# A change to a kernel

A Trainium2 kernel in Tile for eight cores. Each change is traced through the code before it is run; then its result is given, and at the end why.

## The inputs

From the reference program:

~~~python
kernel_name = 'mk_metaformer_d1_conv_nchw96_r2_35d614'
~~~

The reference program's inputs, by name, type and shape, before any split over the cores:

~~~text
x: bfloat16 [4, 48, 128, 128]
L0_conv_w_pc: bfloat16 [12, 12, 3, 3]
L0_conv_w_in: bfloat16 [254, 48, 1, 1]
L0_conv_fft_w: bfloat16 [254, 1, 1, 8, 5]
L0_conv_w_out: bfloat16 [48, 127, 1, 1]
L0_ffn_W1: bfloat16 [192, 48]
L0_ffn_b1: bfloat16 [192]
L0_ffn_W2: bfloat16 [48, 192]
L0_ffn_b2: bfloat16 [48]
~~~

## The kernel

This version passes the check below. Lines that stand in the diff are not repeated here, as marked.

~~~python
import numpy as np
import concourse.bass as bass
from concourse import mybir
from concourse.libnrt import PhysicalAddress, logical_to_physical_core_id
from concourse.replica_groups import get_dma_mask_from_physical
ACT = mybir.ActivationFunctionType
ALU = mybir.AluOpType
AX = mybir.AxisListType
F32, F16, BF16, U16 = mybir.dt.float32, mybir.dt.float16, mybir.dt.bfloat16, mybir.dt.uint16
NODE = 128
MAGIC = float(2**31)
GS = 16.0
def input_shard_spec():
    return {"x": (("core_a", "core_b"), None, None, None)}
def _basis():
    n = np.arange(8)
    B, idx, seen = [], [], set()
    for k1 in range(8):
        for k2 in range(8):
            if (k1, k2) in seen:
                continue
            m = ((-k1) % 8, (-k2) % 8)
            seen |= {(k1, k2), m}
            ph = 2 * np.pi * (k1 * n[:, None] + k2 * n[None, :]) / 8
            kk = (k1, k2) if k2 <= 4 else m
            c, s = np.cos(ph).ravel(), np.sin(ph).ravel()
            B.append(c / np.linalg.norm(c))
            idx.append(kk)
            if m != (k1, k2):
                B.append(s / np.linalg.norm(s))
                idx.append(kk)
    return np.array(B), idx
def _constants():
    B, idx = _basis()
    F = np.zeros((8, 2, 8, 2, 64))
    for p in range(2):
        F[:, p, :, p, :] = B.T.reshape(8, 8, 64)
    F = F.reshape(128, 128)
    G = F.T * GS
    sel = np.zeros((128, 128))
    for f, (a, b) in enumerate(idx):
        for p in range(2):
            if b in (0, 4):
                sel[a * 5 + b, p * 64 + f] += 0.5 / GS
                sel[((-a) % 8) * 5 + b, p * 64 + f] += 0.5 / GS
            else:
                sel[a * 5 + b, p * 64 + f] += 1.0 / GS
    C = 48 * np.eye(48) - 1
    Cm = np.zeros((128, 96))
# ... lines 50 to 58 stand in the diff
    V, S, P, T = nc.vector, nc.scalar, nc.gpsimd, nc.tensor
    cdata = _constants()
    cdram = nc.inline_tensor(cdata, name="kconst")
    mk = np.zeros((2, 128, 2), np.float32)
# ... lines 63 to 74 stand in the diff
                              mybir.DependencyInfo(mybir.DependencyClass.NoSync, mybir.DependencyReason.DATA),
                              reason="accumulation groups of one bank in turn")
        pid = nc.sync.partition_id()
# ... lines 78 to 398 stand in the diff
~~~

## The check

Each version is built for the chip and then run in the instruction-level simulator with its race detector on. The run must end, and the outputs must be finite and agree with the reference within bounds. A version can fail by a data race, a semaphore race, a deadlock, NaN or inf, wrong values, a read of memory that it has not written, or a refusal by the build. The simulator fills memory that was never written with NaN and refuses most reads of bytes that still belong to an earlier tile. Tile gives a tile its slot at its first write; tiles of one tag take their slots in the order in which the code first writes them, while other ready work may be reordered; a deadlock over slots is found when the kernel is built.

## Change 1, to the kernel above

~~~diff
--- before.py
+++ after.py
@@ -50,9 +50,12 @@
     Cm[0:48, 0:48] = C
     Cm[64:112, 48:96] = C
     msk = np.zeros((128, 8))
-    for p in range(96):
-        msk[p, p // 12] = 1
-    return np.concatenate([np.eye(128), F, G, sel, Cm, msk], axis=1).astype(np.float16)
+    ex = np.zeros((128, 128))
+    for e in range(2):
+        for k in range(48):
+            msk[e * 64 + k, e * 4 + k // 12] = 1
+            ex[k % 12, e * 64 + k] = 1
+    return np.concatenate([Cm, np.eye(128), ex, msk, F, G, sel], axis=1).astype(np.float16)
 def kernel(tc, ins, outs):
     nc = tc.nc
     x, out = ins["x"], outs[0]
@@ -63,12 +66,13 @@
     mk[1, 112:, 0] = 1.0
     mk[0, :16, 1] = 1.0
     mdram = nc.inline_tensor(mk, name="kmask")
+    zdram = nc.inline_tensor(np.zeros((16, 2048), np.float32), name="kzero")
     with (
         tc.sbuf_pool(name="persist", bufs=1) as pp,
         tc.sbuf_pool(name="work", bufs=2) as wp,
         tc.psum_pool(name="ps", bufs=1) as ps,
     ):
-        def bank(tag, bufs):
+        def bank():
             return ps.tile([128, 512], F32, name="bank", tag="bank", bufs=8)
         def after(later, earlier):
             tc.add_manual_dep(later.ins, earlier.ins.name,
@@ -78,321 +82,349 @@
         half = nc.sync.snap(pid % 2)
         xr = pp.tile([128, 4, 8, 8, 16], BF16, name="xr")
         xs = pp.tile([128, 4, 8, 8, 16], BF16, name="xs")
-        xh = pp.tile([128, 8, 8, 16], BF16, name="xh")
+        xh = pp.tile([48, 8, 8, 16], BF16, name="xh")
         masks = pp.tile([128, 2], F32, name="masks")
-        V.memset(xh[0:48], 0.0)
-        zdram = nc.inline_tensor(np.zeros((16, 2048), np.float32), name="kzero")
+        cs = pp.tile([128, cdata.shape[1]], F16, name="cs")
+        V.memset(xh[:], 0.0)
+        NC1 = 96 + 128 + 128 + 8
+        nc.scalar.dma_start(out=cs[:, 0:NC1], in_=cdram[:, 0:NC1])
         for p in (48, 112):
             nc.scalar.dma_start(out=xr[p:p + 16].rearrange("p q r w c -> p (q r w c)").bitcast(F32), in_=zdram[:, :])
-        cs = pp.tile([128, cdata.shape[1]], F16, name="cs")
-        nc.scalar.dma_start(out=cs[:], in_=cdram[:, :])
-        for q in range(4):
+        xv = x[0, :, bass.ds(half * 64, 64), :].rearrange("c (q s r) w -> c q s (r w)", q=4, s=2)
+        for q0, q1 in ((0, 1), (1, 2), (2, 4)):
             for s in range(2):
-                nc.sync.dma_start(
-                    out=xr[s * 64:s * 64 + 48, q],
-                    in_=x[0, :, bass.ds(half * 64 + (s * 32 + q * 8), 8), :].rearrange("c r (w k) -> c r w k", k=16),
-                )
+                nc.sync.dma_start(out=xr[s * 64:s * 64 + 48, q0:q1].rearrange("p q r w c -> p q (r w c)"),
+                                  in_=xv[:, q0:q1, s])
         for r in (0, 7):
-            nc.sync.dma_start(out=xh[0:48, :, r, :],
+            nc.sync.dma_start(out=xh[:, :, r, :],
                               in_=x[0, :, bass.ds(64 - half, 1), :].rearrange("c r (w k) -> c (r w) k", k=16))
         nc.sync.dma_start(out=masks[:], in_=mdram[bass.ds(half, 1), :, :].rearrange("o p k -> (o p) k"))
-        o = 0
-        I = cs[:, 0:128]
-        Fm = cs[:, 128:256]
-        Gm = cs[:, 256:384]
-        Sel = cs[:, 384:512]
-        Cm = cs[:, 512:608]
-        Msk = cs[:, 608:616]
-        wi = pp.tile([128, 2, 2, 64], BF16, name="wi")
+        Cm, I, Ex, Msk = cs[:, 0:96], cs[:, 96:224], cs[:, 224:352], cs[:, 352:360]
+        Fm, Gm, Sel = cs[:, 360:488], cs[:, 488:616], cs[:, 616:744]
+        wi = pp.tile([128, 2, 48], BF16, name="wi")
         fw = pp.tile([128, 2, 40], BF16, name="fw")
         wo = pp.tile([48, 128], BF16, name="wo")
-        w1a = pp.tile([128, 2, 64], BF16, name="w1a")
-        w1c = pp.tile([64, 2, 64], BF16, name="w1c")
-        w2 = pp.tile([48, 256], BF16, name="w2")
+        w1a = pp.tile([128, 48], BF16, name="w1a")
+        w1c = pp.tile([64, 48], BF16, name="w1c")
+        w2 = pp.tile([48, 192], BF16, name="w2")
         wpc = pp.tile([12, 12, 9], BF16, name="wpc")
-        bias = pp.tile([128, 3], BF16, name="bias")
-        for t in (wi, wo, w1a, w1c):
-            P.memset(t[:], 0.0)
-        V.memset(bias[:], 0.0)
+        b1r = pp.tile([1, 192], BF16, name="b1r")
+        b2r = pp.tile([1, 48], BF16, name="b2r")
+        P.memset(wo[:, 96:128], 0.0)
         w_in, fft, w_out = ins["L0_conv_w_in"], ins["L0_conv_fft_w"], ins["L0_conv_w_out"]
         W1, b1, W2, b2 = ins["L0_ffn_W1"], ins["L0_ffn_b1"], ins["L0_ffn_W2"], ins["L0_ffn_b2"]
         w_in2 = w_in[:, :, :, :].rearrange("o c a b -> o (c a b)")
         fft2 = fft[:, :, :, :, :].rearrange("o a b r c -> o (a b r c)")
         nc.scalar.dma_start(out=wpc[:], in_=ins["L0_conv_w_pc"][:, :, :, :].rearrange("o i a b -> o i (a b)"))
+        nc.scalar.dma_start(out=cs[:, NC1:], in_=cdram[:, NC1:])
         for h in range(2):
-            nc.scalar.dma_start(out=wi[:, h, 0, 0:48], in_=w_in2[126 * h:126 * h + 128, :])
-            nc.scalar.dma_start(out=wi[:, h, 1, 0:48], in_=w_in2[126 * h:126 * h + 128, :])
-            nc.scalar.dma_start(out=fw[:, h, :], in_=fft2[126 * h:126 * h + 128, :])
+            nc.gpsimd.dma_start(out=wi[:, h, :], in_=w_in2[126 * h:126 * h + 128, :])
+            nc.gpsimd.dma_start(out=fw[:, h, :], in_=fft2[126 * h:126 * h + 128, :])
         nc.scalar.dma_start(out=wo[:, 0:127], in_=w_out[:, :, :, :].rearrange("o c a b -> o (c a b)"))
-        for d in range(2):
-            nc.sync.dma_start(out=w1a[:, d, 0:48], in_=W1[0:128, :])
-            nc.sync.dma_start(out=w1c[:, d, 0:48], in_=W1[128:192, :])
-            nc.sync.dma_start(out=bias[d * 64:d * 64 + 64, 1:2], in_=b1[128:192].rearrange("(p o) -> p o", o=1))
-            nc.sync.dma_start(out=bias[d * 64:d * 64 + 48, 2:3], in_=b2[0:48].rearrange("(p o) -> p o", o=1))
-        nc.sync.dma_start(out=bias[:, 0:1], in_=b1[0:128].rearrange("(p o) -> p o", o=1))
-        nc.sync.dma_start(out=w2[:, 0:192], in_=W2[:, :])
-        nc.sync.dma_start(out=w2[:, 192:256], in_=W2[:, 128:192])
+        nc.scalar.dma_start(out=w1a[:], in_=W1[0:128, :])
+        nc.scalar.dma_start(out=w1c[:], in_=W1[128:192, :])
+        nc.scalar.dma_start(out=w2[:], in_=W2[:, :])
+        nc.scalar.dma_start(out=b1r[:], in_=b1[:].rearrange("(o p) -> o p", o=1))
+        nc.scalar.dma_start(out=b2r[:], in_=b2[:].rearrange("(o p) -> o p", o=1))
         def quant(dst, src):
             V.tensor_scalar(out=dst.bitcast(U16), in0=src.bitcast(U16), scalar1=MAGIC, scalar2=MAGIC,
                             op0=ALU.add, op1=ALU.subtract)
-        wblk = pp.tile([96, 9, 8, 12], F16, name="wblk")
-        wpx = pp.tile([12, 9, 8, 12], BF16, name="wpx")
-        V.tensor_copy(out=wpx[:], in_=wpc[:].rearrange("o i t -> o t i").unsqueeze(2).to_broadcast([12, 9, 8, 12]))
-        wp_ps = bank("m", 2)
-        for t in range(9):
-            T.matmul(wp_ps[0:96, t * 12:(t + 1) * 12],
-                     lhsT=wpx[:, t].rearrange("o g i -> o (g i)"),
-                     rhs=I[0:12, 0:12], start=True, stop=True)
-        V.tensor_tensor(
-            out=wblk[:],
-            in0=wp_ps[0:96, 0:108].rearrange("p (t o) -> p t o", o=12).unsqueeze(2).to_broadcast([96, 9, 8, 12]),
-            in1=Msk[0:96, :].unsqueeze(1).unsqueeze(3).to_broadcast([96, 9, 8, 12]), op=ALU.mult)
+        xt = pp.tile([128, 4, 8, 2, 64], F16, name="xt")
+        xt12 = pp.tile([128, 960], F16, name="xt12")
+        P.memset(xt[:, :, :, :, 48:64], 0.0)
+        x12 = xt12[:].rearrange("p (w g c) -> p w g c", w=8, g=10)
+        ss = pp.tile([128, 80], F32, name="ss1")
+        rst = pp.tile([128, 80], F32, name="rst1")
+        neghalf = pp.tile([128, 16], F32, name="neghalf")
+        eps1 = pp.tile([128, 1], F32, name="eps1")
+        dummy = pp.tile([128, 2], F32, name="dummy")
+        V.memset(eps1[:], 2304.0e-6)
+        V.memset(neghalf[:], -0.5)
+        S.activation(out=dummy[:, 0:1], in_=eps1[:], func=ACT.Sqrt)
+        def rstd1(k):
+            S.activation(out=rst[:, k], in_=ss[:, k], func=ACT.Sqrt, bias=eps1[:], scale=1.0 / 48)
+            V.reciprocal(out=rst[:, k], in_=rst[:, k])
+        def ln1(q):
+            V.tensor_copy(out=xs[:, q].rearrange("p w r c -> p r w c"), in_=xr[:, q])
+            dps = []
+            for w0 in (0, 4):
+                dp = bank()
+                dps.append(dp)
+                for j in range(4):
+                    T.matmul(dp[:, j * 96:(j + 1) * 96], lhsT=xs[:, q, w0 + j].rearrange("p r c -> p (r c)"), rhs=Cm,
+                             start=True, stop=True)
+                k0 = q * 16 + w0 * 2
+                sq = wp.tile([128, 384], F32, name="sq", bufs=4)
+                S.activation(out=sq[:], in_=dp[:, 0:384], func=ACT.Square)
+                V.tensor_reduce(out=ss[:, k0:k0 + 8], in_=sq[:].rearrange("p (k c) -> p k c", c=48), axis=AX.X, op=ALU.add)
+            rstd1(slice(q * 16, q * 16 + 16))
+            for w0, dp in zip((0, 4), dps):
+                k0 = q * 16 + w0 * 2
+                d4 = dp[:, 0:384].rearrange("p (w s c) -> p w s c", w=4, s=2)
+                r4 = rst[:, k0:k0 + 8].rearrange("p (w s) -> p w s", s=2).unsqueeze(3)
+                V.tensor_tensor(out=x12[:, w0:w0 + 4, 1 + 2 * q:3 + 2 * q, :], in0=d4[:, :, :, 0:12],
+                                in1=r4.to_broadcast([128, 4, 2, 12]), op=ALU.mult)
+                V.tensor_tensor(out=xt[:, q, w0:w0 + 4, :, 12:48], in0=d4[:, :, :, 12:48],
+                                in1=r4.to_broadcast([128, 4, 2, 36]), op=ALU.mult)
+        def ln1_halo():
+            xhp = bank()
+            for w in range(8):
+                T.matmul(xhp[:, w * 48:(w + 1) * 48], lhsT=xh[:, w].rearrange("p r c -> p (r c)"), rhs=Cm[0:48, 0:48],
+                         start=True, stop=True)
+            sq = wp.tile([128, 384], F32, name="sq", bufs=4)
+            S.activation(out=sq[:], in_=xhp[:, 0:384], func=ACT.Square)
+            V.tensor_reduce(out=ss[:, 64:72], in_=sq[:].rearrange("p (w c) -> p w c", w=8), axis=AX.X, op=ALU.add)
+            rstd1(slice(64, 72))
+            for e in range(2):
+                rm = pp.tile([128, 8], F32, name=f"rm{e}")
+                V.tensor_scalar(out=rm[:], in0=rst[:, 64:72], scalar1=masks[:, e:e + 1], scalar2=None, op0=ALU.mult)
+                V.tensor_tensor(out=x12[:, :, 9 * e, :],
+                                in0=xhp[:, 0:384].rearrange("p (w c) -> p w c", w=8)[:, :, 0:12],
+                                in1=rm[:].unsqueeze(2).to_broadcast([128, 8, 12]), op=ALU.mult)
+        wblk = pp.tile([128, 9, 2, 64], F16, name="wblk")
+        P.memset(wblk[:], 0.0)
+        w12 = pp.tile([12, 9, 12], F16, name="w12")
+        def conv_weights():
+            wa = bank()
+            for t in range(9):
+                T.matmul(wa[0:12, t * 12:(t + 1) * 12], lhsT=wpc[:, :, t], rhs=I[0:12, 0:12], start=True, stop=True)
+            V.tensor_copy(out=w12[:].rearrange("p t o -> p (t o)"), in_=wa[0:12, 0:108])
+            wb = bank()
+            T.matmul(wb[:, 0:108], lhsT=Ex[0:12, :], rhs=w12[:].rearrange("p t o -> p (t o)"), start=True, stop=True)
+            for e in range(2):
+                V.tensor_tensor(
+                    out=wblk[:, :, e, 0:48].rearrange("p t (g o) -> p t g o", g=4),
+                    in0=wb[:, 0:108].rearrange("p (t o) -> p t o", o=12).unsqueeze(2).to_broadcast([128, 9, 4, 12]),
+                    in1=Msk[:, e * 4:e * 4 + 4].unsqueeze(1).unsqueeze(3).to_broadcast([128, 9, 4, 12]), op=ALU.mult)
+        XPs, cvs = [], []
+        for h in range(2):
+            XPs.append(pp.tile([128, 6, 130], F16, name=f"XP{h}"))
+            cvs.append(pp.tile([128, 8, 64], F16, name=f"cv{h}"))
+            P.memset(XPs[h][:], 0.0)
+        def conv(h):
+            XP, cv = XPs[h], cvs[h]
+            for w0 in (0, 4):
+                tp = bank()
+                prev = None
+                for j in range(4):
+                    b = (w0 + j) * 120 + (1 + 4 * h) * 12
+                    for e in range(2):
+                        rows = slice(e * 64, e * 64 + 48)
+                        c0 = j * 96
+                        own = (16, 96, 0, 80) if e == 0 else (0, 80, 48, 128)
+                        halo = (0, 16, -12, 112, 128) if e == 0 else (80, 96, 12, 0, 16)
+                        m = T.matmul(tp[rows, c0 + own[0]:c0 + own[1]], lhsT=xt12[:, b:b + 48],
+                                     rhs=I[:, own[2]:own[3]], start=True, stop=True)
+                        T.matmul(tp[rows, c0 + halo[0]:c0 + halo[1]], lhsT=xt12[:, b + halo[2]:b + halo[2] + 48],
+                                 rhs=I[:, halo[3]:halo[4]], start=True, stop=True)
+                for e in range(2):
+                    rows = slice(e * 64, e * 64 + 48)
+                    S.copy(out=XP[rows, :, 1 + w0 * 16:65 + w0 * 16].rearrange("p r (w c) -> p w r c", c=16),
+                           in_=tp[rows, 0:384].rearrange("p (w r c) -> p w r c", w=4, r=6))
+            cp = bank()
+            for t in range(9):
+                dy, dx = t // 3, t % 3
+                T.matmul(cp[:], lhsT=wblk[:, t].rearrange("p e c -> p (e c)"),
+                         rhs=XP[:, dy:dy + 4, dx:dx + 128], start=t == 0, stop=t == 8)
+            S.copy(out=cv[:].rearrange("p w (r c) -> p r w c", r=4),
+                   in_=cp[:].rearrange("p (r w c) -> p r w c", r=4, w=8))
+            tb = bank()
+            for w in range(8):
+                for e in range(2):
+                    T.matmul(tb[e * 64:e * 64 + 64, w * 48:w * 48 + 48], lhsT=cv[:, w], rhs=I[:, e * 64:e * 64 + 48],
+                             start=True, stop=True)
+            for k in range(2):
+                S.copy(out=xt[:, 2 * h + k, :, :, 0:12],
+                       in_=tb[:, 0:384].rearrange("p (w k s c) -> p k w s c", w=8, k=2, s=2)[:, k])
         WinT = pp.tile([128, 2, 2, 128], F16, name="WinT")
-        P.memset(WinT[:], 0.0)
-        wi_ps = bank("m", 2)
-        for h in range(2):
-            T.matmul(wi_ps[:, h * 128:h * 128 + 127], lhsT=wi[:, h].rearrange("p d c -> p (d c)"),
-                     rhs=I[:, h:h + 127], start=True, stop=True)
-        for d in range(2):
-            S.copy(out=WinT[d * 64:d * 64 + 64, d, :, 0:127],
-                   in_=wi_ps[d * 64:d * 64 + 64, 0:256].rearrange("p (h c) -> p h c", h=2)[:, :, 0:127])
         fwT = pp.tile([40, 2, 128], F16, name="fwT")
-        V.memset(fwT[:], 0.0)
-        fw_ps = bank("m", 2)
-        for h in range(2):
-            T.matmul(fw_ps[0:40, h * 128:h * 128 + 127], lhsT=fw[:, h, :], rhs=I[:, h:h + 127], start=True, stop=True)
-        V.tensor_copy(out=fwT[:, :, 0:127], in_=fw_ps[0:40, 0:256].rearrange("p (h c) -> p h c", h=2)[:, :, 0:127])
         Wf = pp.tile([128, 256], F32, name="Wf")
-        wf_ps = bank("m", 2)
-        T.matmul(wf_ps[:, 0:256], lhsT=Sel[0:40, :], rhs=fwT[:].rearrange("p h c -> p (h c)"), start=True, stop=True)
-        V.tensor_copy(out=Wf[:], in_=wf_ps[:, 0:256])
         woT = pp.tile([128, 2, 128], F16, name="woT")
         cwT = pp.tile([128, 48], F16, name="cwT")
-        P.memset(woT[:], 0.0)
-        wo_ps = bank("m", 2)
-        T.matmul(wo_ps[:, 0:48], lhsT=wo[:, :], rhs=I[0:48, 0:48], start=True, stop=True)
-        T.matmul(wo_ps[:, 64:112], lhsT=wo[:, :], rhs=Cm[0:48, 0:48], start=True, stop=True)
-        S.mul(out=woT[:, 0, 0:48], in_=wo_ps[:, 0:48], mul=GS)
-        S.mul(out=woT[:, 1, 64:112], in_=wo_ps[:, 0:48], mul=GS)
-        S.mul(out=cwT[:], in_=wo_ps[:, 64:112], mul=GS)
         w1r = pp.tile([128, 3, 128], F16, name="w1r")
         W1T = pp.tile([128, 3, 128], F16, name="W1T")
-        P.memset(w1r[:], 0.0)
-        w1_ps = bank("m", 2)
-        T.matmul(w1_ps[:, 0:128], lhsT=w1a[:].rearrange("p d c -> p (d c)"), rhs=I, start=True, stop=True)
-        T.matmul(w1_ps[:, 128:192], lhsT=w1c[:].rearrange("p d c -> p (d c)"), rhs=I[0:64, 0:64], start=True, stop=True)
-        for d in range(2):
-            r = slice(d * 64, d * 64 + 64)
-            V.tensor_copy(out=w1r[r, d, :], in_=w1_ps[r, 0:128])
-            V.tensor_copy(out=w1r[r, 2, d * 64:d * 64 + 64], in_=w1_ps[r, 128:192])
-        quant(W1T[:], w1r[:])
         w2r = pp.tile([128, 3, 128], F16, name="w2r")
         W2T = pp.tile([128, 3, 128], F16, name="W2T")
-        P.memset(w2r[:], 0.0)
-        w2_ps = bank("m", 2)
-        T.matmul(w2_ps[:, 0:48], lhsT=w2[:, 0:128], rhs=I[0:48, 0:48], start=True, stop=True)
-        T.matmul(w2_ps[:, 64:112], lhsT=w2[:, 128:256],
-                 rhs=I[0:48, 0:48], start=True, stop=True)
-        for d in range(2):
-            r = slice(d * 64, d * 64 + 64)
-            V.tensor_copy(out=w2r[:, d, d * 64:d * 64 + 48], in_=w2_ps[:, 0:48])
-            V.tensor_copy(out=w2r[r, 2, d * 64:d * 64 + 48], in_=w2_ps[r, 64:112])
-        quant(W2T[:], w2r[:])
         bq = pp.tile([128, 3], F32, name="bq")
         b16 = pp.tile([128, 3], F16, name="b16")
-        V.tensor_copy(out=b16[:], in_=bias[:])
-        quant(b16[:], b16[:])
-        V.tensor_copy(out=bq[:], in_=b16[:])
-        xt = pp.tile([128, 4, 8, 2, 64], F16, name="xt")
-        xt12 = pp.tile([128, 8 * 10 * 12 + 32], F16, name="xt12")
-        P.memset(xt[:, :, :, :, 48:64], 0.0)
-        P.memset(xt12[:], 0.0)
-        x12 = xt12[:, 0:960].rearrange("p (w g c) -> p w g c", w=8, g=10)
-        sq = pp.tile([128, 4, 8, 96], F32, name="sq1")
-        ss = pp.tile([128, 72], F32, name="ss1")
-        rst = pp.tile([128, 72], F32, name="rst1")
-        neghalf = pp.tile([128, 72], F32, name="neghalf")
-        V.memset(neghalf[:], -0.5)
-        V.memset(ss[:], 1.0)
-        eps1 = pp.tile([128, 1], F32, name="eps1")
-        V.memset(eps1[:], 2304.0e-6)
-        def rstd1(dst, src):
-            S.activation(out=dst, in_=src, func=ACT.Sqrt, bias=eps1[:], scale=1.0 / 48)
-            V.reciprocal(out=dst, in_=dst)
-        def rstd(dst, src, eps, n):
+        for t in (WinT, woT, w1r, w2r, fwT, b16):
+            P.memset(t[:], 0.0)
+        def weights_a():
+            wps = bank()
+            for d in range(2):
+                r = slice(d * 64, d * 64 + 48)
+                for h in range(2):
+                    T.matmul(wps[r, h * 128:h * 128 + 127], lhsT=wi[:, h, :], rhs=I[:, h:h + 127], start=True, stop=True)
+                V.tensor_copy(out=WinT[r, d, :, 0:127],
+                              in_=wps[r, 0:256].rearrange("p (h c) -> p h c", h=2)[:, :, 0:127])
+            fps = bank()
+            for h in range(2):
+                T.matmul(fps[0:40, h * 128:h * 128 + 127], lhsT=fw[:, h, :], rhs=I[:, h:h + 127], start=True, stop=True)
+            V.tensor_copy(out=fwT[:, :, 0:127], in_=fps[0:40, 0:256].rearrange("p (h c) -> p h c", h=2)[:, :, 0:127])
+            fps2 = bank()
+            T.matmul(fps2[:, 0:256], lhsT=Sel[0:40, :], rhs=fwT[:].rearrange("p h c -> p (h c)"), start=True, stop=True)
+            V.tensor_copy(out=Wf[:], in_=fps2[:, 0:256])
+        def weights_b():
+            wps = bank()
+            T.matmul(wps[:, 0:48], lhsT=wo[:, :], rhs=I[0:48, 0:48], start=True, stop=True)
+            T.matmul(wps[:, 64:112], lhsT=wo[:, :], rhs=Cm[0:48, 0:48], start=True, stop=True)
+            S.mul(out=woT[:, 0, 0:48], in_=wps[:, 0:48], mul=GS)
+            S.mul(out=woT[:, 1, 64:112], in_=wps[:, 0:48], mul=GS)
+            S.mul(out=cwT[:], in_=wps[:, 64:112], mul=GS)
+            w1p, w2p, bp = bank(), bank(), bank()
+            T.matmul(w2p[:, 0:48], lhsT=w2[:, 0:128], rhs=I[0:48, 0:48], start=True, stop=True)
+            T.matmul(bp[:, 0:1], lhsT=b1r[:, 0:128], rhs=I[0:1, 0:1], start=True, stop=True)
+            for d in range(2):
+                r, rf = slice(d * 64, d * 64 + 48), slice(d * 64, d * 64 + 64)
+                T.matmul(w1p[r, 0:128], lhsT=w1a[:], rhs=I, start=True, stop=True)
+                T.matmul(w1p[r, 128:192], lhsT=w1c[:], rhs=I[0:64, 0:64], start=True, stop=True)
+                S.copy(out=w1r[r, d, :], in_=w1p[r, 0:128])
+                S.copy(out=w1r[r, 2, d * 64:d * 64 + 64], in_=w1p[r, 128:192])
+                T.matmul(w2p[rf, 64:112], lhsT=w2[:, 128:192], rhs=I[0:48, 0:48], start=True, stop=True)
+                S.copy(out=w2r[:, d, d * 64:d * 64 + 48], in_=w2p[:, 0:48])
+                S.copy(out=w2r[rf, 2, d * 64:d * 64 + 48], in_=w2p[rf, 64:112])
+                T.matmul(bp[rf, 1:2], lhsT=b1r[:, 128:192], rhs=I[0:1, 0:1], start=True, stop=True)
+                T.matmul(bp[r, 2:3], lhsT=b2r[:, :], rhs=I[0:1, 0:1], start=True, stop=True)
+                S.copy(out=b16[r, 2:3], in_=bp[r, 2:3])
+            S.copy(out=b16[:, 0:2], in_=bp[:, 0:2])
+            quant(W1T[:], w1r[:])
+            quant(W2T[:], w2r[:])
+            quant(b16[:], b16[:])
+            V.tensor_copy(out=bq[:], in_=b16[:])
+        def rstd2(dst, src, eps, n):
             P.tensor_scalar(out=dst, in0=src, scalar1=1.0 / 48, scalar2=2304.0 * eps, op0=ALU.mult, op1=ALU.add)
             P.tensor_tensor(out=dst, in0=dst, in1=neghalf[:, 0:n], op=ALU.pow)
-        xhp = bank("m", 2)
-        for w in range(8):
-            T.matmul(xhp[:, w * 48:(w + 1) * 48], lhsT=xh[0:48, w].rearrange("p r c -> p (r c)"), rhs=Cm[0:48, 0:48],
-                     start=True, stop=True)
-        xhsq = pp.tile([128, 384], F32, name="xhsq")
-        S.activation(out=xhsq[:], in_=xhp[:, 0:384], func=ACT.Square)
-        V.tensor_reduce(out=ss[:, 64:72], in_=xhsq[:].rearrange("p (w c) -> p w c", w=8), axis=AX.X, op=ALU.add)
-        rstd1(rst[:, 64:72], ss[:, 64:72])
-        for e in range(2):
-            rm = pp.tile([128, 8], F32, name=f"rm{e}")
-            V.tensor_scalar(out=rm[:], in0=rst[:, 64:72], scalar1=masks[:, e:e + 1], scalar2=None, op0=ALU.mult)
-            V.tensor_tensor(out=x12[:, :, 9 * e, :], in0=xhp[:, 0:384].rearrange("p (w c) -> p w c", w=8)[:, :, 0:12],
-                            in1=rm[:].unsqueeze(2).to_broadcast([128, 8, 12]), op=ALU.mult)
-        for q in range(4):
-            V.tensor_copy(out=xs[:, q].rearrange("p w r c -> p r w c"), in_=xr[:, q])
+        tqs = []
+        for k in range(2):
+            tqs.append(pp.tile([128, 8, 2, 64], F16, name=f"tq{k}"))
+            P.memset(tqs[k][:, :, :, 48:64], 0.0)
+        gs = {}
+        def front(q):
+            XF = wp.tile([128, 8, 128], F16, name="XF")
+            zf = wp.tile([128, 8, 2, 256], F16, name="zf")
+            ga = wp.tile([128, 2, 8, 128], F16, name="ga")
+            g = wp.tile([128, 2, 8, 128], F16, name="g")
+            gs[q] = g
+            tq = tqs[q % 2]
             for w0 in (0, 4):
-                dp = bank("z", 2)
+                fp = bank()
                 for j in range(4):
-                    T.matmul(dp[:, j * 96:(j + 1) * 96], lhsT=xs[:, q, w0 + j].rearrange("p r c -> p (r c)"), rhs=Cm, start=True, stop=True)
-                k0 = q * 16 + w0 * 2
-                S.activation(out=sq[:, q, w0:w0 + 4, :].rearrange("p w c -> p (w c)"), in_=dp[:, 0:384], func=ACT.Square)
-                V.tensor_reduce(out=ss[:, k0:k0 + 8],
-                                in_=sq[:, q, w0:w0 + 4, :].rearrange("p w (s c) -> p (w s) c", s=2),
-                                axis=AX.X, op=ALU.add)
-                rstd1(rst[:, k0:k0 + 8], ss[:, k0:k0 + 8])
-                d4 = dp[:, 0:384].rearrange("p (w s c) -> p w s c", w=4, s=2)
-                r4 = rst[:, k0:k0 + 8].rearrange("p (w s) -> p w s", s=2).unsqueeze(3)
-                V.tensor_tensor(out=xt[:, q, w0:w0 + 4, :, 12:48], in0=d4[:, :, :, 12:48],
-                                in1=r4.to_broadcast([128, 4, 2, 36]), op=ALU.mult)
-                V.tensor_tensor(out=x12[:, w0:w0 + 4, 1 + q:9:4, :], in0=d4[:, :, :, 0:12],
-                                in1=r4.to_broadcast([128, 4, 2, 12]), op=ALU.mult)
-        XP = pp.tile([128, 10, 130], F16, name="XP")
-        P.memset(XP[:], 0.0)
-        hp = bank("a", 1)
-        for e, sh, r in ((0, 0, 112), (1, 24, 0)):
-            for w in range(8):
-                T.matmul(hp[:, e * 128 + w * 16:e * 128 + w * 16 + 16], lhsT=xt12[:, w * 120 + sh:w * 120 + sh + 128],
-                         rhs=I[:, r:r + 16], start=True, stop=True)
-        S.copy(out=XP[0:96, 0:10:9, 1:129], in_=hp[0:96, 0:256].rearrange("p (e c) -> p e c", e=2))
-        for w0 in (0, 4):
-            tp = bank("b", 1)
-            for j in range(4):
-                b = (w0 + j) * 120 + 12
-                T.matmul(tp[:, j * 128:(j + 1) * 128], lhsT=xt12[:, b:b + 128], rhs=I, start=True, stop=True)
-            S.copy(out=XP[0:96, 1:9, 1 + w0 * 16:65 + w0 * 16].rearrange("p r (w c) -> p w r c", c=16),
-                   in_=tp[0:96, :].rearrange("p (w r c) -> p w r c", w=4, r=8))
-        cv = pp.tile([96, 8, 128], F16, name="cv")
-        for r0 in (0, 4):
-            cp = bank("h", 2)
-            for t in range(9):
-                dy, dx = t // 3, t % 3
-                T.matmul(cp[0:96, :], lhsT=wblk[:, t].rearrange("p g c -> p (g c)"),
-                         rhs=XP[0:96, r0 + dy:r0 + dy + 4, dx:dx + 128], start=t == 0, stop=t == 8)
-            S.copy(out=cv[:, :, r0 * 16:r0 * 16 + 64].rearrange("p w (r c) -> p r w c", r=4),
-                   in_=cp[0:96, :].rearrange("p (r w c) -> p r w c", r=4, w=8))
-        for w0 in (0, 4):
-            tp = bank("m", 2)
-            for j in range(4):
-                T.matmul(tp[:, j * 96:(j + 1) * 96], lhsT=cv[:, w0 + j], rhs=I[0:96, 0:96], start=True, stop=True)
-            for s in range(2):
-                S.copy(out=xt[:, :, w0:w0 + 4, s, 0:12],
-                       in_=tp[:, 0:384].rearrange("p (w s q c) -> p s q w c", w=4, s=2, q=4)[:, s])
-        recv = pp.tile([128, 8, 4, 1024], BF16, name="recv")
-        with tc.collective(replica_groups=[list(range(8))], shared_outs=[recv[:]], sems=4) as cc:
-            for q in range(4):
-                XF = wp.tile([128, 8, 128], F16, name="XF")
-                for w0 in (0, 4):
-                    fp = bank("m", 2)
-                    for j in range(4):
-                        T.matmul(fp[:, j * 128:(j + 1) * 128], lhsT=xt[:, q, w0 + j].rearrange("p s c -> p (s c)"),
-                                 rhs=Fm, start=True, stop=True)
-                    S.copy(out=XF[:, w0:w0 + 4, :].rearrange("p w f -> p (w f)"), in_=fp[:])
-                zf = wp.tile([128, 8, 2, 256], F16, name="zf")
-                for w in range(8):
-                    zp = bank("z", 2)
+                    T.matmul(fp[:, j * 128:(j + 1) * 128], lhsT=xt[:, q, w0 + j].rearrange("p s c -> p (s c)"),
+                             rhs=Fm, start=True, stop=True)
+                S.copy(out=XF[:, w0:w0 + 4, :].rearrange("p w f -> p (w f)"), in_=fp[:])
+                for w in range(w0, w0 + 4):
+                    zp = bank()
                     T.matmul(zp[:], lhsT=XF[:, w, :], rhs=WinT[:].rearrange("p s h c -> p (s h c)"), start=True, stop=True)
                     V.tensor_tensor(out=zf[:, w], in0=zp[:].rearrange("p (s c) -> p s c", s=2),
                                     in1=Wf[:].unsqueeze(1).to_broadcast([128, 2, 256]), op=ALU.mult)
-                ga = wp.tile([128, 2, 8, 128], F16, name="ga")
-                g = wp.tile([128, 2, 8, 128], F16, name="g")
                 for s in range(2):
-                    for w0 in (0, 4):
-                        ap_, bp_ = bank("a", 1), bank("b", 1)
-                        for j in range(4):
-                            T.matmul(ap_[:, j * 128:(j + 1) * 128], lhsT=zf[:, w0 + j, s, 0:128], rhs=Gm, start=True, stop=True)
-                            T.matmul(bp_[:, j * 128:(j + 1) * 128], lhsT=zf[:, w0 + j, s, 128:256], rhs=Gm, start=True, stop=True)
-                        gav = ga[:, s, w0:w0 + 4].rearrange("p w k -> p (w k)")
-                        S.activation(out=gav, in_=ap_[:], func=ACT.Gelu)
-                        V.scalar_tensor_tensor(out=g[:, s, w0:w0 + 4].rearrange("p w k -> p (w k)"), in0=bp_[:],
-                                               scalar=1.0 / GS, in1=gav, op0=ALU.mult, op1=ALU.mult)
-                tq = wp.tile([128, 8, 2, 64], F16, name="tq")
-                tn = wp.tile([128, 8, 2, 64], F16, name="tn")
-                P.memset(tq[:, :, :, 48:64], 0.0)
-                sq2 = wp.tile([128, 2, 384], F32, name="sq2")
-                ss2 = wp.tile([128, 16], F32, name="ss2")
-                rs2 = wp.tile([128, 16], F32, name="rs2")
-                for hf in range(2):
-                    dp = bank("m", 2)
-                    prev = None
+                    ap_, bp_ = bank(), bank()
                     for j in range(4):
-                        w = hf * 4 + j
-                        for s in range(2):
-                            c0 = j * 96 + s * 48
-                            m0 = T.matmul(dp[:, c0:c0 + 48], lhsT=xs[:, q, w].rearrange("p r c -> p (r c)"),
-                                          rhs=Cm[:, s * 48:s * 48 + 48], start=True, stop=False)
-                            m1 = T.matmul(dp[:, c0:c0 + 48], lhsT=g[:, s, w], rhs=cwT[:], start=False, stop=True)
-                            if prev is not None:
-                                after(m0, prev)
-                            prev = m1
-                    S.activation(out=sq2[:, hf], in_=dp[:, 0:384], func=ACT.Square)
-                    k = slice(hf * 8, hf * 8 + 8)
-                    V.tensor_reduce(out=ss2[:, k], in_=sq2[:, hf].rearrange("p (k c) -> p k c", c=48), axis=AX.X, op=ALU.add)
-                    rstd(rs2[:, k], ss2[:, k], 1e-5, 8)
-                    V.tensor_tensor(out=tn[:, hf * 4:hf * 4 + 4, :, 0:48],
-                                    in0=dp[:, 0:384].rearrange("p (w s c) -> p w s c", w=4, s=2),
-                                    in1=rs2[:, k].rearrange("p (w s) -> p w s", s=2).unsqueeze(3).to_broadcast([128, 4, 2, 48]),
-                                    op=ALU.mult)
-                    quant(tq[:, hf * 4:hf * 4 + 4, :, 0:48], tn[:, hf * 4:hf * 4 + 4, :, 0:48])
-                ob = wp.tile([128, 8, 8, 16], BF16, name="ob")
-                for hf in range(2):
-                    w0 = hf * 4
-                    tp = bank("m", 2)
+                        T.matmul(ap_[:, j * 128:(j + 1) * 128], lhsT=zf[:, w0 + j, s, 0:128], rhs=Gm, start=True, stop=True)
                     for j in range(4):
-                        T.matmul(tp[:, j * 128:(j + 1) * 128], lhsT=tq[:, w0 + j].rearrange("p s c -> p (s c)"), rhs=I,
-                                 start=True, stop=True)
-                    tT = wp.tile([128, 512], F16, name="tT")
-                    S.copy(out=tT[:], in_=tp[:])
-                    hq = wp.tile([128, 3, 512], F16, name="hq")
-                    for m in range(3):
-                        hps = bank("h", 2)
-                        T.matmul(hps[:], lhsT=W1T[:, m], rhs=tT[:], start=True, stop=True)
-                        h16 = wp.tile([128, 512], F16, name="h16", bufs=3)
-                        S.copy(out=h16[:], in_=hps[:])
-                        hr = wp.tile([128, 512], F16, name="hr", bufs=3)
-                        bc = bq[:, 0:1] if m < 2 else bq[:, 1:2]
-                        V.tensor_scalar(out=hr[:], in0=h16[:], scalar1=bc, scalar2=0.0, op0=ALU.add, op1=ALU.max)
-                        quant(hq[:, m], hr[:])
-                    yp = bank("m", 2)
-                    for m in range(3):
-                        T.matmul(yp[:], lhsT=W2T[:, m], rhs=hq[:, m], start=m == 0, stop=m == 2)
-                    y16 = wp.tile([128, 512], F16, name="y16")
-                    S.copy(out=y16[:], in_=yp[:])
-                    yb = wp.tile([128, 512], F16, name="yb")
-                    V.tensor_scalar(out=yb[:], in0=y16[:], scalar1=bq[:, 2:3], scalar2=None, op0=ALU.add)
-                    xp2 = bank("h", 2)
+                        T.matmul(bp_[:, j * 128:(j + 1) * 128], lhsT=zf[:, w0 + j, s, 128:256], rhs=Gm, start=True, stop=True)
+                    gav = ga[:, s, w0:w0 + 4].rearrange("p w k -> p (w k)")
+                    S.activation(out=gav, in_=ap_[:], func=ACT.Gelu)
+                    V.scalar_tensor_tensor(out=g[:, s, w0:w0 + 4].rearrange("p w k -> p (w k)"), in0=bp_[:],
+                                           scalar=1.0 / GS, in1=gav, op0=ALU.mult, op1=ALU.mult)
+                dp = bank()
+                prev = None
+                for j in range(4):
                     for s in range(2):
-                        T.matmul(xp2[:], lhsT=woT[:, s], rhs=g[:, s, w0:w0 + 4].rearrange("p w k -> p (w k)"),
-                                 start=s == 0, stop=False)
-                    T.matmul(xp2[:], lhsT=I, rhs=xs[:, q, w0:w0 + 4].rearrange("p w r c -> p (w r c)"), start=False, stop=True)
-                    V.tensor_tensor(out=ob[:, :, w0:w0 + 4, :].rearrange("p r w c -> p w r c"),
-                                    in0=xp2[:].rearrange("p (w r c) -> p w r c", w=4, r=8),
-                                    in1=yb[:].rearrange("p (w r c) -> p w r c", w=4, r=8), op=ALU.add)
-                for arm in tc.SwitchCoreId([mybir.EngineType.Pool, mybir.EngineType.SP], n=NODE):
-                    me = arm.logical % 8
-                    root = logical_to_physical_core_id(arm.logical - me, arm.node_id_4, trn_type="TRN2")
-                    if me == 0:
-                        nc.gpsimd.dma_start(out=recv[:, 0, q, :], in_=ob[:].rearrange("p r w c -> p (r w c)"))
-                        n = sum(
-                            get_dma_mask_from_physical(
-                                logical_to_physical_core_id(arm.logical + r, arm.node_id_4, trn_type="TRN2"), root
-                            ).bit_count() for r in range(1, 8))
+                        c0 = j * 96 + s * 48
+                        m0 = T.matmul(dp[:, c0:c0 + 48], lhsT=xs[:, q, w0 + j].rearrange("p r c -> p (r c)"),
+                                      rhs=Cm[:, s * 48:s * 48 + 48], start=True, stop=False)
+                        m1 = T.matmul(dp[:, c0:c0 + 48], lhsT=g[:, s, w0 + j], rhs=cwT[:], start=False, stop=True)
+                        if prev is not None:
+                            after(m0, prev)
+                        prev = m1
+                sq2 = wp.tile([128, 384], F32, name="sq2")
+                ss2 = wp.tile([128, 8], F32, name="ss2")
+                rs2 = wp.tile([128, 8], F32, name="rs2")
+                tn = wp.tile([128, 4, 2, 48], F16, name="tn")
+                S.activation(out=sq2[:], in_=dp[:, 0:384], func=ACT.Square)
+                V.tensor_reduce(out=ss2[:], in_=sq2[:].rearrange("p (k c) -> p k c", c=48), axis=AX.X, op=ALU.add)
+                rstd2(rs2[:], ss2[:], 1e-5, 8)
+                V.tensor_tensor(out=tn[:], in0=dp[:, 0:384].rearrange("p (w s c) -> p w s c", w=4, s=2),
+                                in1=rs2[:].rearrange("p (w s) -> p w s", s=2).unsqueeze(3).to_broadcast([128, 4, 2, 48]),
+                                op=ALU.mult)
+                quant(tq[:, w0:w0 + 4, :, 0:48], tn[:])
+        def back(q):
+            g, tq = gs[q], tqs[q % 2]
+            ob = wp.tile([128, 8, 8, 16], BF16, name="ob")
+            for w0 in (0, 4):
+                tp = bank()
+                for j in range(4):
+                    T.matmul(tp[:, j * 128:(j + 1) * 128], lhsT=tq[:, w0 + j].rearrange("p s c -> p (s c)"), rhs=I,
+                             start=True, stop=True)
+                tT = wp.tile([128, 512], F16, name="tT")
+                S.copy(out=tT[:], in_=tp[:])
+                h16 = wp.tile([128, 3, 512], F16, name="h16")
+                hq = wp.tile([128, 3, 512], F16, name="hq")
+                for m in range(3):
+                    hps = bank()
+                    T.matmul(hps[:], lhsT=W1T[:, m], rhs=tT[:], start=True, stop=True)
+                    S.copy(out=h16[:, m], in_=hps[:])
+                V.tensor_scalar(out=h16[:, 0:2], in0=h16[:, 0:2], scalar1=bq[:, 0:1], scalar2=0.0, op0=ALU.add, op1=ALU.max)
+                V.tensor_scalar(out=h16[:, 2], in0=h16[:, 2], scalar1=bq[:, 1:2], scalar2=0.0, op0=ALU.add, op1=ALU.max)
+                quant(hq[:], h16[:])
+                yp = bank()
+                for m in range(3):
+                    T.matmul(yp[:], lhsT=W2T[:, m], rhs=hq[:, m], start=m == 0, stop=m == 2)
+                y16 = wp.tile([128, 512], F16, name="y16")
+                S.copy(out=y16[:], in_=yp[:])
+                yb = wp.tile([128, 512], F16, name="yb")
+                V.tensor_scalar(out=yb[:], in0=y16[:], scalar1=bq[:, 2:3], scalar2=None, op0=ALU.add)
+                xp2 = bank()
+                for s in range(2):
+                    T.matmul(xp2[:], lhsT=woT[:, s], rhs=g[:, s, w0:w0 + 4].rearrange("p w k -> p (w k)"),
+                             start=s == 0, stop=False)
+                T.matmul(xp2[:], lhsT=I, rhs=xs[:, q, w0:w0 + 4].rearrange("p w r c -> p (w r c)"), start=False, stop=True)
+                V.tensor_tensor(out=ob[:, :, w0:w0 + 4, :].rearrange("p r w c -> p w r c"),
+                                in0=xp2[:].rearrange("p (w r c) -> p w r c", w=4, r=8),
+                                in1=yb[:].rearrange("p (w r c) -> p w r c", w=4, r=8), op=ALU.add)
+            return ob
+        recv = pp.tile([128, 8, 4, 1024], BF16, name="recv")
+        ov = out[:, :, :, :].rearrange("b c (h q s r) w -> q s c b h (r w)", h=2, q=4, s=2)
+        def send(cc, q, ob):
+            obf = ob[:].rearrange("p r w c -> p (r w c)")
+            for arm in tc.SwitchCoreId([mybir.EngineType.Pool, mybir.EngineType.SP], n=NODE):
+                me = arm.logical % 8
+                root = logical_to_physical_core_id(arm.logical - me, arm.node_id_4, trn_type="TRN2")
+                if me == 0:
+                    n = sum(
+                        get_dma_mask_from_physical(
+                            logical_to_physical_core_id(arm.logical + r, arm.node_id_4, trn_type="TRN2"), root
+                        ).bit_count() for r in range(1, 8))
+                    for s in range(2):
+                        nc.sync.dma_start(out=ov[q, s, :, 0, 0], in_=obf[s * 64:s * 64 + 48])
+                    if q == 0:
                         cc.wait_entry_barrier(synchronizes=[recv[:]])
-                        cc.wait_inc(cc.sems[q], n, acquire=[recv[:]])
-                        for r in range(8):
-                            for s in range(2):
-                                row = (r % 2) * 64 + s * 32 + q * 8
-                                nc.sync.dma_start(
-                                    out=out[r // 2, :, row:row + 8, :].rearrange("c r w -> c (r w)"),
-                                    in_=recv[s * 64:s * 64 + 48, r, q, :])
-                    else:
-                        pa = PhysicalAddress.from_phys(root, node_id=arm.node_id_4)
-                        cc.remote_dma(recv[:, me, q, :], ob[:].rearrange("p r w c -> p (r w c)"),
-                                      remote_sem=cc.sems[q], pid=pa.pnc, routing_id=pa.rid,
-                                      dma_engine_mask=get_dma_mask_from_physical(int(arm) % 128, root))
+                    cc.wait_inc(cc.sems[q], n, acquire=[recv[:]])
+                    for s in range(2):
+                        r = slice(s * 64, s * 64 + 48)
+                        nc.sync.dma_start(out=ov[q, s, :, :, 1], in_=recv[r, 1:8:2, q])
+                        nc.sync.dma_start(out=ov[q, s, :, 1:4, 0], in_=recv[r, 2:8:2, q])
+                else:
+                    pa = PhysicalAddress.from_phys(root, node_id=arm.node_id_4)
+                    cc.remote_dma(recv[:, me, q, :], obf,
+                                  remote_sem=cc.sems[q], pid=pa.pnc, routing_id=pa.rid,
+                                  dma_engine_mask=get_dma_mask_from_physical(int(arm) % 128, root))
+        with tc.collective(replica_groups=[list(range(8))], shared_outs=[recv[:]], sems=4) as cc:
+            conv_weights()
+            ln1(0)
+            ln1(1)
+            ln1_halo()
+            ln1(2)
+            conv(0)
+            ln1(3)
+            S.activation(out=dummy[:, 1:2], in_=rst[:, 63:64], func=ACT.Gelu)
+            weights_a()
+            weights_b()
+            front(0)
+            conv(1)
+            for q in range(4):
+                ob = back(q)
+                if q < 3:
+                    front(q + 1)
+                send(cc, q, ob)
~~~

### Trace

1. Hunks in order.
- `_constants`: new `ex`, `msk` re-laid as (e, g), concatenation order now `Cm, eye, ex, msk, F, G, sel`.
- `bank()`: one tag "bank" with eight buffers.
- Loads: `xh` shrinks to 48 partitions, `cs` is loaded in two parts, `x` loads use strips of 8 rows ordered (q s r).
- Weights: `wi`, `w1a`, `w1c`, `w2` lose their duplicates, and biases become rows `b1r`, `b2r`.
- LN1: `ss`, `rst`, `xt12` lose their memsets, and `sq` becomes a four-buffer work tile.
- Convolution: two halves h with half-strips e, `XP` and `cv` per h, `wblk` built through `Ex`.
- Weight transposes write at partitions 0 and 64.
- The loop splits into `front`, `back`, `send`; the root writes its own part straight to `out`, and the entry barrier is waited for only at q 0.

2. Constants. Widths 96, 128, 128, 8, 128, 128, 128 give starts 0, 96, 224, 352, 360, 488, 616, end 744. The slices `Cm, I, Ex, Msk` and `Fm, Gm, Sel` match, and `NC1` is 360, so the two loads cover every column.

3. Who writes all of `xr` and `xh`? The loads take q ranges 0:1, 1:2, 2:4 for both s into partitions 0–47 and 64–111; each side is [48, nq, 1024]. Partitions 48–63 and 112–127 get the 2048 fp32 zeros, exactly 8192 bytes. The row for (q, s, r) is 16q+8s+r. `xh` is zeroed entirely, then rows 0 and 7 are loaded. Closed.

4. Is `xt12` read where never written? It has 960 columns: 8 windows, 10 groups, 12 channels. `ln1(q)` writes groups 1+2q and 2+2q; `ln1_halo` writes 0 and 9. Before `conv(0)` come q 0, 1, the halo and 2, so groups 0–6 and 9 exist. `conv(0)` has b = 120w+12: own groups 1–4, upper halo 0–3, lower halo 2–5. `conv(1)` has b = 120w+60: own 5–8, halos 4–7 and 6–9, and it comes after `ln1(3)`. The last index is 840+60+12+48 = 960, the tile's end. Closed.

5. `ss` and `rst` have 80 columns. Reads are q*16 to q*16+16 and 64:72, each written just before. The `dummy` Gelu reads column 63, written by `ln1(3)`. The first dummy call reads `eps1`, set by memset. `neghalf[:, 0:8]` lies inside 16 columns.

6. Convolution values. For e 0, output columns 16–95 take pixels 0–79 (rows 0–4) and columns 0–15 take pixels 112–127 of the group above. For e 1, columns 0–79 take pixels 48–127 (rows 3–7) and 80–95 take row 0 of the group below. That is six rows, in `XP` columns 1–128 with zero borders. Each read of `tp[rows, 0:384]` stays on 48 written partitions and all 4×96 columns.

7. Weights for it. `wa[i, o]` is `wpc[o, i, t]` through the identity. `Ex` copies row k%12 to partition e*64+k, and `Msk[:, e*4+g]` keeps only k//12 == g. So `wblk` is block diagonal over (e, g); partitions 48–63 get zero products and columns 48–63 keep the memset. `cp` is thus written on 128 partitions, and `cv` is finite everywhere. The taps read `XP[:, dy:dy+4, dx:dx+128]`, at most row 5 and column 129. Closed.

8. Return path. `tb[e*64:e*64+64, w*48:...]` uses 64 pixels of half e and `I[:, e*64:e*64+48]`, so partition e*64+pix is the pixel in the 8×16 window. The 48 columns are groups 4h+1 to 4h+4, which is (k, s) with q = 2h+k. The copy to `xt[:, 2 * h + k, :, :, 0:12]` has [128, 8, 2, 12] on both sides. `front(0)` and `front(1)` need `conv(0)`; `front(2)` and `front(3)` need `conv(1)`, which stands before them.

9. Does any bank hold colliding groups or row tiles? The Trainium skill's PSUM page warns that a `first_mm` clears bits over a bank and its quadrants, and that different row tiles may not write one bank together. The new outputs at partitions 0 and 64 are column tiles, and every operand starts at row 0, so no disjoint row tiles share a bank: `w1p` mixes K=128 with K=64, but both use the lower rows. Those groups are single matmuls, so cleared bits lose nothing. In `dp`, the accumulating pairs are chained by `after(m0, prev)`; `cp`, `yp`, `xp2` each own a bank. Closed.

10. Weight preparation. `WinT`, `w1r`, `w2r`, `woT`, `fwT`, `b16` are zeroed, then filled on the rows that were written in PSUM: `r` is 48 wide, `rf` 64 wide. `bp[:, 0:2]` has column 0 on 128 partitions and column 1 on both 64 halves; column 2 is read only on `r`. `wo` column 127 is zeroed by the memset of 96:128, and the load takes 0:127. Biases are transposed with K=1 and `I[0:1, 0:1]`, the same numbers as the old columns.

11. Can eight slots of one tag deadlock? `ln1` holds two, `weights_b` four, `front` at most a few (`fp`, `zp`, `ap_`, `bp_`, `dp`), `back` likewise. No tile's last reader needs a bank eight tiles later, and first writes follow code order. In `weights_b` the order is `wps`, `w2p`, `bp`, `w1p`, all within eight. Work tiles: `g` of q 2 needs `g` of q 0, last read in `back(0)`; `ob` of q 2 needs `send(0)`, which precedes `back(1)`. `tqs[0]` is rewritten by `front(2)`, after `back(0)`. No cycle.

12. Quantised path. `h16` takes bias and maximum in place over identical addresses; m 0 and 1 use `bq[:, 0:1]`, m 2 uses `bq[:, 1:2]`, as before. `tq` columns 48–63 are zeroed once and only 0:48 rewritten. Operands keep their engines; GpSimd handles only SBUF tiles.

13. Output. `ov[q, s, :, 0, 0]` is [48, 1024] from the root's `obf`. `recv[r, 1:8:2, q]` holds cores 1, 3, 5, 7, matching b 0–3 at h 1; `recv[r, 2:8:2, q]` holds 2, 4, 6, matching b 1–3 at h 0. Core slot 0 of `recv` is now neither written nor read. All 16 strips of each image are covered once.

14. Is `if q == 0: cc.wait_entry_barrier(...)` enough? Each q has its own `cc.sems[q]` with count n over seven peers, so no other increment meets a wait. The barrier names `recv[:]` and each later `wait_inc` acquires `recv[:]`, so later waits follow it. The barrier opens once per collective. The collective's inner code is not printed; nothing visible makes the later barriers needed, though this stays the least certain point. Peers wait on nothing the root does in `send`, so no hang shows.

15. Space: `recv` is 64 KiB, the main persistent tiles (`xr`, `xs`, `xt` at 8 KiB each and smaller ones) about 45 KiB, work tiles about 70 KiB, well under the roughly 208 KiB usable.

16. No fault was found. The riskiest new access is the read of `xt12` without its memset; `ln1(2)` before `conv(0)` closes it. The single entry barrier is the remaining doubt. The forecast is a pass.

Verdict before the run: it passes the check (chance of passing: 80 in 100).

### Result

The version passed the check.

## Why change 1 passed

A near version read memory that it had not written, or went out of bounds:

~~~text
concourse.bass_interp.WorkerFailure: Worker process crashed during simulation: 1 (exit code 1), 2 (exit code 1), 3 (exit code 1), 4 (exit code 1), 5 (exit code 1), 6 (exit code 1), 7 (exit code 1), 8 (exit code 1)
Worker 1 raised RuntimeError: Attempt to read data for sbuf tensor cwT_169 (id: 37) accessed memory that's uninitialized
(The other workers' errors are in this exception's `raised`, and on stderr.)
~~~

From that version to this one:

~~~diff
--- before.py
+++ after.py
@@ -421,7 +421,7 @@
             S.activation(out=dummy[:, 1:2], in_=rst[:, 63:64], func=ACT.Gelu)
             weights_a()
+            weights_b()
             front(0)
             conv(1)
-            weights_b()
             for q in range(4):
                 ob = back(q)
~~~

`front(0)` is the first code to read `cwT`, in `m1 = T.matmul(dp[:, c0:c0 + 48], lhsT=g[:, s, w0 + j], rhs=cwT[:], start=False, stop=True)`. The only writer of that tile is `S.mul(out=cwT[:], in_=wps[:, 64:112], mul=GS)` in `weights_b`. Unlike `WinT`, `woT`, `w1r`, `w2r`, `fwT` and `b16`, it has no memset.

This version calls `weights_a()`, `weights_b()`, then `front(0)`, so the write is traced before the read and Tile orders the matmul after it.

The near version called `weights_b()` only after `front(0)` and `conv(1)`. The read then had no earlier writer to depend on. The message "sbuf tensor cwT_169 ... accessed memory that's uninitialized" names exactly that tile. It does not name the instruction, but the `m1` matmul in `front` is the only reader of that tile, so it is the one. The other results of `weights_b` (`woT`, `W1T`, `W2T`, `bq`) are first read in `back(0)`, which follows in both versions, so only `cwT` was exposed.

The deciding rule is the simulator's refusal of never-written bytes, shown by the message, together with the call order in the code. `xt12`, which lost its memset in this change, is safe: each column that `conv(0)` or `conv(1)` reads is written before that call, although groups 7 and 8 are written only after `conv(0)`, by `ln1(3)`.

On a chip. No chip run of this version is shown, and a pass in the simulator leaves that open.

The trace in hindsight. The forecast was right, but the trace never tested the order of `cwT`. Step 10 lists the zeroed tiles and omits it, and step 16 ranks `xt12` riskiest. Steps 4, 6, 7 and 8 recount correctly.

Step 1 is false where it says that `rst` loses a memset: the earlier kernel set `ss` and `xt12`, but never `rst`. Step 12, "Operands keep their engines", is too broad: the copies into `w1r`, `w2r` and `b16`, which feed `quant`, move from `V` to `S`.

In step 14, "so later waits follow it" is loose: `wait_inc` here declares a count and holds no engine. It is this core's later reads of `recv` that wait for the count.

Step 15, "about 45 KiB", is false: the persistent tiles other than `recv` come to about 49.5 KiB. With 64 KiB and about 69 KiB of work tiles the total is about 182 KiB, which still fits.

The doubt in step 14 about the single barrier rested on unprinted collective code; the pass settles it for the checker only.

To carry over. When setup code is grouped into functions and called in a new order, list each tile that has no memset, and check that what each function reads of it is written before that call.
